# A change to a kernel

A Trainium2 kernel in raw Bass. Each change is traced through the code before it is run; then its result is given, and at the end why.

## The inputs

From the reference program:

~~~python
kernel_name = 'mk_seq_preln_d2_jaxref_r8_92dc67'
~~~

The reference program's inputs, by name, type and shape:

~~~text
L0_attn_x: float32 [8, 512, 128]
L0_attn_wq: float32 [128, 128]
L0_attn_wk: float32 [32, 128]
L0_attn_wv: float32 [32, 128]
L0_attn_wo: float32 [128, 128]
L0_ffn_router_w: float32 [128, 8]
L0_ffn_router_b: float32 [8]
L0_ffn_w1: float32 [8, 128, 1024]
L0_ffn_w2: float32 [8, 512, 128]
L1_attn_W_q: float32 [128, 128]
L1_attn_W_dkv: float32 [128, 32]
L1_attn_W_uk: float32 [32, 128]
L1_attn_W_uv: float32 [32, 128]
L1_attn_W_o: float32 [128, 128]
L1_attn_ln_gamma: float32 [32]
L1_attn_ln_beta: float32 [32]
L1_ffn_gate_w: float32 [8, 128]
L1_ffn_gate_b: float32 [8]
L1_ffn_w1: float32 [8, 128, 512]
L1_ffn_b1: float32 [8, 512]
L1_ffn_w2: float32 [8, 512, 128]
L1_ffn_b2: float32 [8, 128]
~~~

## The kernel

This version passes the check below. Parts that the changes do not touch are left out, as marked.

~~~python
import concourse.bass as bass
from concourse import mybir
from contextlib import ExitStack
from dataclasses import dataclass, field
F32 = mybir.dt.float32
BF16 = mybir.dt.bfloat16
I32 = mybir.dt.int32
ALU = mybir.AluOpType
ACT = mybir.ActivationFunctionType
AX = mybir.AxisListType.X
P = 128
BATCHES, SEQ, DIM = 8, 512, 128
QT = SEQ // P
TILES = BATCHES * QT
HEADS, HD = 16, 8
HALF_HEADS = HEADS // 2
KV0 = 4
LATENT = 32
EXPERTS = 8
FFN = 512
FCH = FFN // P
HALVES = 2
GB = BATCHES // HALVES
GT = GB * QT
TOPK = (1, 2)
SLOTS = tuple(GT * k + EXPERTS - 1 for k in TOPK)
MAXSLOTS = max(SLOTS)
EPS = 1e-5
SCALE = float(HD) ** -0.5
NEG = -3.0e38
VW = HD + 1
CW = 32
VROW = HEADS * VW + CW - VW
GROUPS = 6
RUNS_OF_Q = ((0, 3, 0, 0), (3, 2, 1, 0), (5, 1, 2, 0))
RUNS_OF_K = ((0, 3, 0, 1), (3, 2, 0, 1), (5, 1, 0, 0))
PAIRS = HEADS // 2
HALF_PAIRS = PAIRS // 2
ROWS = GROUPS * HD
MAXROWS = ROWS + 3
STACKS = 2
UNITS = (((0, 0, 0),), ((1, 0, 0),),
         ((0, 1, 0), (0, 3, 384)), ((1, 1, 0), (1, 3, 384)),
         ((0, 2, 0), (1, 2, 256)))
MASKS = {1: (2, SEQ, (0,)), 3: (2, SEQ, (0, 384)), 4: (1, 256, (0,))}
MASKS_A_QUAD = 4
C_ID, C_FIRST, C_ONE, C_RANK, C_THR, C_SLOT, C_HALF = 0, 128, 256, 264, 272, 288, 328
C_ALL = 332
M_UP, M_LOW, M_MASK_UP, M_MASK_LOW, M_TRI, MASK_COLS = 0, 128, 256, 384, 448, 576
PAIR_OF_ONES = 1.0 + 0x3F80 / 2.0 ** 23
BEHIND = 2
EXPD = 10
MAX_UNITS = sum(-(-HALF_PAIRS // (QT // (t + 1))) for t in range(QT))
FILL_SLOTS = 8
FILLS = (10.0, 11.0, 12.0, 13.0, 85.0, 95.0, 105.0, 115.0, 125.0, 135.0)
FIRST_PREP, FIRST_SCORES = 8.0, 76.0
AHEAD = (72.0, 82.0)
LAG = 3.0
LENGTHS = (37.0,) * 4 + (45.0,) * 4 + (50.0,) * 4 + (50.0,) * 4
GAP = 20.0
HURRY = (30.0,30.0)
SCATTER = ((1.8, 1.2), (1.4, 1.0))
EXPERTS_AFTER = ((6.0, 6.0), (60.0, 6.0))
SLOT = ((2.6,2.6),(4.2,2.4))
COMBINE = ((1.6, 2.0), (2.0, 1.0))
W1_COLS = (2 * FFN, FFN + FCH + DIM)
W1_RING = (4, 6)
OUT_GROUP = 2
W1_AHEAD = 10.0
DMA = 16
@dataclass
class Use:
    bank: int
    needs: list
    after: int
# ... lines 76 to 89 left out
def heads_a_bank(t):
    return SEQ // ((t + 1) * P)
class Timetable:
    def __init__(self):
        self.steps = []
    def put(self, at, kind, layer=0, b=0, x=None, y=None):
        self.steps.append(Step(kind, layer, b, x, y, at))
    def prep(self, layer, b, at, free):
        def put(after, *step):
            self.put(at + after, step[0], layer, b, *step[1:])
        put(0.0, "stats", "xn")
# ... lines 101 to 131 left out
    def maxima(self, layer, b, f, at, each):
        for t in range(QT):
            for p0 in range(0, HALF_PAIRS, heads_a_bank(t)):
                self.put(at, "max", layer, b, f, (t, p0))
                at += each
        at += 2.2
        for kind, after in (("m_hi", 0.0), ("m_mid", 1.8), ("m_park", 3.0), ("m_load", 5.2)):
            self.put(at + after, kind, layer, b, f)
        return at + 9.0
    def core(self, layer, b, at, each):
        for quad in range(4):
            for u in range(len(UNITS)):
                self.put(at, "score", layer, b, quad, u)
                at += each
            self.put(at + LAG - 1.5, "values", layer, b, quad, 0)
            self.put(at + LAG, "values", layer, b, quad, 1)
            self.put(at + LAG + 3.4, "normalise", layer, b, quad)
        at += LAG + 3.4
        self.put(at + 2.6, "turn_ctx", layer, b)
        self.put(at + 4.4, "project", layer, b)
        return at + 7.0
    def after(self, layer, b, at):
        last = b % GB == GB - 1
        if last:
            at -= HURRY[layer]
        self.put(at, "stats", layer, b, "half")
        self.put(at + 3.6, "norm", layer, b, "half")
        self.put(at + 5.6, "turn", layer, b, "half")
        self.put(at + 8.0, "logits", layer, b)
        if last:
            self.put(at + 10.0, "route", layer, b // GB)
            self.put(at + 11.0, "choose", layer, b // GB)
            self.put(at + 15.0 + 3.0 * layer, "places", layer, b // GB)
        return at + 23.0 + 4.0 * layer
    def scatter(self, layer, g, x, at, each):
        for t in range(QT * x, QT * x + QT):
            for k in range(TOPK[layer]):
                self.put(at, "scatter", layer, g, x, (t, k))
                at += each
        return at
    def combine(self, layer, g, x, at, each):
        for t in range(QT * x, QT * x + QT):
            for k in range(TOPK[layer]):
                self.put(at, "combine", layer, g, x, (t, k))
                at += each
        if layer == 1:
            self.put(at, "store", layer, g, x)
        return at
# ... lines 180 to 192 left out
def schedule():
# ... lines 194 to 196 left out
    for n, at in enumerate(FILLS):
        table.put(at, "fill", x=n)
    starts, end = [], 0.0
    for n, length in enumerate(LENGTHS):
        layer, b = n // BATCHES, n % BATCHES
        at = starts[-1] + LENGTHS[n - 1] + (GAP if n == BATCHES else 0.0) if n else FIRST_SCORES
# ... lines 203 to 211 left out
        else:
            each = min(length, LENGTHS[n - 1]) / 2 / MAX_UNITS
            table.maxima(layer, b, 0, at - MAX_UNITS * each - 11.0, each)
            table.maxima(layer, b, 1, at - 11.0, each)
        done = table.core(layer, b, at, length / 4 / len(UNITS))
        if layer == 0:
            for e in range(2):
                table.put(at + 2.0 + 16.0 * e, "load_expert", b // GB, 2 * (b % GB) + e)
        chosen = table.after(layer, b, done)
        if b % GB == GB - 1:
            g = b // GB
            for x in range(GB):
                chosen = table.scatter(layer, g, x, chosen, SCATTER[layer][g])
            end = table.experts(layer, g, max(chosen + EXPERTS_AFTER[layer][g], end + 12.0), SLOT[layer][g])
            at = end + 9.0
            for x in range(GB):
                at = table.combine(layer, g, x, at, COMBINE[layer][g])
    return sorted(table.steps, key=lambda s: s.at)
PARTS = {
    "set_ones": (("dve", 3.4),), "load_rest": (("sp", 10.0),), "fill": (("sp", 0.6),), "load_expert": (("sp", 0.5),),
    "stats": (("dve", 2.0), ("pool", 1.1)), "norm": (("pool", 1.7),), "turn": (("pe", 0.5), ("act", 0.6)),
    "q0": (("pe", 0.9), ("act", 0.6), ("dve", 0.7)), "kv0": (("pe", 0.8), ("act", 0.8), ("dve", 0.3)),
    "lat": (("pe", 0.5), ("act", 0.3)), "lat_turn": (("pe", 0.4), ("act", 0.6)), "v1": (("pe", 0.9), ("act", 0.6)),
    "rotate": (("pe", 0.9), ("dve", 0.7)), "sum": (("pool", 1.3),), "hi": (("act", 0.6), ("dve", 0.7)),
    "mid": (("act", 0.6), ("pool", 1.0)), "park": (("sp", 1.5),), "stacks": (("sp", 2.0),),
    "max": (("pe", 0.5), ("dve", 1.15)), "m_hi": (("pe", 0.2), ("act", 0.3), ("dve", 0.3)), "m_mid": (("act", 0.3), ("pool", 0.4)),
    "m_park": (("sp", 0.5),), "m_load": (("sp", 1.0),),
    "score": (("pe", 0.5), ("act", 1.0), ("pool", 0.65)), "values": (("pe", 1.1), ("act", 0.6)),
    "normalise": (("pe", 0.5), ("dve", 0.9)), "turn_ctx": (("pe", 0.5), ("act", 0.6)), "project": (("pe", 0.9), ("dve", 0.7)),
    "logits": (("pe", 0.3), ("dve", 0.2)), "route": (("dve", 1.0), ("act", 0.4)), "choose": (("dve", 6.0),),
    "places": (("pe", 0.2), ("dve", 9.0)), "scatter": (("pool", 1.0),), "fetch_w1": (("sp", 0.5),), "fetch": (("sp", 0.5),),
    "turn_rows": (("pe", 0.5), ("act", 0.6)), "first": (("pe", 1.8), ("act", 0.6), ("dve", 1.4)),
    "second": (("pe", 0.9), ("dve", 0.3), ("sp", 0.5)), "combine": (("pool", 1.0), ("dve", 0.4)), "store": (("sp", 0.5),)}
PARTS_L1 = {"first": (("pe", 0.9), ("act", 1.4)), "choose": (("dve", 11.0),), "places": (("pe", 0.2), ("dve", 11.0))}
LANDS = {"load_rest": 8.0, "fill": 5.0, "load_expert": 5.0, "park": 2.8, "stacks": 4.6, "m_park": 1.8, "m_load": 2.0, "scatter": 2.4,
         "fetch_w1": 4.6, "fetch": 3.0, "second": 2.4, "combine": 2.5}
RING_OF = {kind: "misc" for kind in ("turn", "q0", "kv0", "lat", "rotate", "lat_turn", "v1", "m_hi", "normalise", "values", "turn_ctx",
                                     "project", "logits", "places", "turn_rows", "second")}
RING_OF.update({kind: "pairs" for kind in ("max", "score", "first")})
RINGS = {"misc": (6, 7), "pairs": (0, 2, 4)}
NOT_BEFORE = ("set_ones", "load_rest", "fill", "load_expert")
XT_KINDS = ("turn", "turn_ctx")
HAND_OVER = 0.2
LATE = float("inf")
class Plan:
    def __init__(self):
        self.steps = schedule()
        self.place = {(s.kind, s.layer, s.b, s.x, s.y): s for s in self.steps}
        self.orders = {engine: [] for engine in ("pe", "act", "dve", "pool", "sp")}
        self.users = {"xt": [], "small": []}
        number = {}
        for s in self.steps:
            s.n = number.get(s.kind, 0)
            number[s.kind] = s.n + 1
        self.by_kind = {kind: self.numbered(kind) for kind in number}
        self.rings_by_number()
        self.make_orders()
        self.fill_banks()
    def parts(self, s):
        parts = (PARTS_L1 if s.layer else PARTS).get(s.kind) or PARTS[s.kind]
        if s.kind == "values":
            return parts if s.y else parts[:1]
        if s.kind == "score":
            return tuple((e, us * len(MASKS[s.y][2]) if e == "pool" else us) for e, us in parts if e != "pool" or s.y in MASKS)
        if s.kind == "second" and s.x % OUT_GROUP != OUT_GROUP - 1 and s.x != SLOTS[s.layer] - 1:
            return parts[:2]
        if s.kind == "stacks" and s.layer == 0:
            return (("sp", 3.0),)
        return parts
    def rings_by_number(self):
        turn_of = {}
        for s in self.steps:
            name, size = {"score": ("expd", EXPD), "fetch": ("fetch", 2), "turn_rows": ("turn_rows", 2), "first": ("first", 2),
                          "second": ("out", 3), "fetch_w1": (f"w1{s.layer}", W1_RING[s.layer]), "combine": ("gathered", 4)
                          }.get(s.kind, (None, 1))
            if name and (s.kind != "second" or s.x % OUT_GROUP == 0):
                k = turn_of.get(name, 0)
                s.slot, s.turn = k % size, k // size
                turn_of[name] = k + 1
    def before(self, s, n):
        return self.by_kind[s.kind][s.n - n] if s.n >= n else None
    def users_of_xt(self, s):
        if s.kind == "turn_ctx":
            return [self.of("project", s.layer, s.b)]
        if s.x == "half":
            return [self.of("logits", s.layer, s.b)]
        if s.layer == 0:
            return [self.of("q0", 0, s.b), self.of("kv0", 0, s.b)]
        return [self.of("lat", 1, s.b), self.of("rotate", 1, s.b, "q", 1)]
    def needs(self, s, engine):
        of, layer, b, x, y = self.of, s.layer, s.b, s.x, s.y
        n = layer * BATCHES + b
        def at(kind, k, *rest):
            return (self.of(kind, k // BATCHES, k % BATCHES, *rest),) if k >= 0 else ()
        def done(engine, *steps):
            return [(step, engine) for step in steps if step]
# ... lines 308 to 327 left out
        if s.kind in ("q0", "kv0"):
# ... lines 329 to 335 left out
        if s.kind in ("lat", "rotate") and x != "k" and engine == "pe":
# ... lines 337 to 339 left out
        if s.kind == "lat_turn":
            if engine == "pe":
                return done("pool", of("norm", 1, b, "lat"))
            return done("pe", of("v1", 1, b - 1), of("rotate", 1, b - 1, "k", 1)) if b else []
        if s.kind == "v1":
            return done("act", of("lat_turn", 1, b)) if engine == "pe" else done("pe", *at("values", n - 3, 3, 1))
        if s.kind == "rotate":
            if engine == "pe":
                return done("act", of("lat_turn", 1, b))
            split = ("mid", 1, b, "q") if x == "k" else ("mid", layer if b else 0, b - 1 if b else BATCHES - 1, "k")
            return done("pool", of(*split))
        if s.kind == "sum":
            return done("dve", of("rotate", 1, b, x, 1))
        if s.kind == "hi":
            return done("pool", of("sum", 1, b, x)) + done("sp", *at("park", n - 1, x)) if engine == "act" else []
        if s.kind == "mid" and engine == "act":
            return done("dve", of("hi", 1, b, x) if layer else of("q0" if x == "q" else "kv0", 0, b))
        if s.kind == "park":
            return done("pool", of("mid", layer, b, x)) + done("sp", *at("stacks", n - 2, 0), *at("stacks", n - 2, 1))
        if s.kind == "stacks":
            out = done("sp", of("park", layer, b, "q"), of("park", layer, b, "k")) + done("pe", *at("score", n - 2, 2 * x + 1, len(UNITS) - 1))
            return out + (done("dve", of("set_ones", 0, 0, 1)) if n == 1 else [])
        if s.kind == "max":
            if engine == "pe":
                return done("sp", of("stacks", layer, b, x))
            return done("pe", *at("m_hi", n - 1, x))
        if s.kind == "m_hi":
            if engine == "pe":
                return done("dve", of("max", layer, b, x, (QT - 1, HALF_PAIRS - 1)))
            return done(*(("sp", self.of_maximum(s, "m_park")) if engine == "act" else ("pool", self.of_maximum(s, "m_mid"))))
        if s.kind == "m_mid" and engine == "act":
            return done("dve", of("m_hi", layer, b, x))
        if s.kind == "m_park":
            return done("pool", of("m_mid", layer, b, x)) + done("sp", *at("m_load", n - 1, x))
        if s.kind == "m_load":
            return done("sp", of("m_park", layer, b, x), of("stacks", layer, b, x))
        if s.kind == "score":
            if engine == "pe":
                return done("sp", of("m_load", layer, b, x // 2))
# ... lines 379 to 451 left out
    def of_maximum(self, s, kind):
        return self.by_kind[kind][s.n - 1] if s.n else None
    def route_before(self, s):
        k = 2 * s.layer + s.b // GB - 1
        return [(self.of("choose", k // 2, k % 2), "dve")] if k >= 0 and s.b % GB == 0 else []
    def last_combine(self, layer, g):
        return self.of("combine", layer, g, GB - 1, (GT - 1, TOPK[layer] - 1))
    def last_first(self, s):
        return self.of("first", s.layer, s.b, min(4 * s.x + 3, SLOTS[s.layer] - 1))
    def make_orders(self):
        free = dict.fromkeys(self.orders, 0.0)
        bank_free = {bank: 0.0 for ring in RINGS.values() for bank in ring}
        queues, at_part, number, halves = {}, {}, {}, {}
        for s in self.steps:
            at_part[id(s)] = 0
            queues.setdefault((self.parts(s)[0][0], s.kind, s.x if s.kind in ("stats", "norm", "turn") else None), []).append(s)
        heads = dict.fromkeys(queues, 0)
        known = {}
        def ready(s, engine, k):
            if (id(s), k) not in known:
                at = s.at if s.kind in NOT_BEFORE else 0.0
                if k:
                    at = max(at, s.done[self.parts(s)[k - 1][0]] + HAND_OVER)
                for step, by in self.needs(s, engine):
                    if by not in step.done:
                        return LATE
                    at = max(at, step.done[by] + HAND_OVER)
                known[id(s), k] = at
            at = known[id(s), k]
            if s.kind in XT_KINDS and engine == "act" and len(self.users["xt"]) >= 3:
                for step in self.users_of_xt(self.users["xt"][-3]):
                    at = max(at, step.done.get("pe", LATE) + HAND_OVER)
            if s.kind == "stats" and engine == "dve" and len(self.users["small"]) >= 2:
                old = self.users["small"][-2]
                at = max(at, self.of("norm", old.layer, old.b, old.x).done.get("pool", LATE))
            if engine == "pe" and s.kind in RING_OF and not (s.kind == "values" and s.y) and not (s.kind == "first" and s.layer and s.x % 2):
                at = max(at, min(bank_free[bank] for bank in RINGS[RING_OF[s.kind]]) + HAND_OVER)
            return at
        left = sum(len(self.parts(s)) for s in self.steps)
        while left:
            best = None
            for (engine, kind, x), queue in queues.items():
                k = heads[engine, kind, x]
                if k == len(queue):
                    continue
                s = queue[k]
                at = max(ready(s, engine, at_part[id(s)]), free[engine])
                key = (at, s.at)
                if at < LATE and (best is None or key < best[0]):
                    best = (key, (engine, kind, x), s)
            (at, _), name, s = best
            engine, k, parts = name[0], at_part[id(s)], self.parts(s)
            heads[name] += 1
            left -= 1
            at_part[id(s)] += 1
            us = parts[k][1]
            free[engine] = at + us
            s.done[engine] = at + us + (LANDS.get(s.kind, 0.0) if engine == "sp" or (engine == "pool" and s.kind in ("scatter", "combine")) else 0.0)
            self.orders[engine].append(s)
            if k + 1 < len(parts):
                follow = (parts[k + 1][0], s.kind, "follows")
                queues.setdefault(follow, []).append(s)
                heads.setdefault(follow, 0)
            if k == 0 and s.kind in ("stats", "norm", "turn"):
                s.n = number.get(s.kind, 0)
                number[s.kind] = s.n + 1
            if s.kind in XT_KINDS and engine == "act":
                self.users["xt"].append(s)
                n = len(self.users["xt"]) - 1
                s.slot, s.turn = n % 3, n // 3
            if s.kind == "stats" and engine == "dve":
                self.users["small"].append(s)
                s.slot = s.n % 2
            self.take_bank(s, engine, at + us, bank_free, halves)
    def take_bank(self, s, engine, at, bank_free, halves):
        if s.kind not in RING_OF:
            return
        ring = RINGS[RING_OF[s.kind]]
        if engine == "pe":
            if s.kind == "values" and s.y:
                s.uses = self.of("values", s.layer, s.b, s.x, 0).uses
            elif s.kind == "first" and s.layer and s.x % 2:
                s.uses = [(self.of("first", 1, s.b, s.x - 1).uses[0][0] + 1, 1)]
# ... lines 535 to 545 left out
    def fill_banks(self):
        self.read_out, self.told, self.inside = [0] * 8, [0] * 8, [None] * 8
        for s in self.orders["pe"]:
            if s.kind == "values" and s.y:
                s.uses = self.of("values", s.layer, s.b, s.x, 0).uses
            else:
                s.uses = [self.fill(bank, s.kind != "values", banks) for bank, banks in s.uses]
    def fill(self, bank, told, banks):
        self.read_out[bank] += 1
        self.told[bank] += told
        use = Use(bank, [], self.read_out[bank], self.told[bank])
        for i in range(bank, bank + banks):
            if self.inside[i] and (self.inside[i].bank, self.inside[i].after) not in use.needs:
                use.needs.append((self.inside[i].bank, self.inside[i].after))
            self.inside[i] = use
        return use
    def order(self, engine):
        return self.orders[engine]
    def of(self, kind, layer=0, b=0, x=None, y=None):
        return self.place[kind, layer, b, x, y]
    def numbered(self, kind):
        return sorted((s for s in self.steps if s.kind == kind), key=lambda s: s.n)
def two_layers(nc, d):
    with ExitStack() as ctx:
        def sb(name, shape, dt=F32):
            return ctx.enter_context(nc.sbuf_tensor(name, shape, dt))
        def sem(name):
            return ctx.enter_context(nc.semaphore(name))
        def sems(name, n):
            return [sem(f"{name}{i}") for i in range(n)]
        plan = Plan()
        of = plan.of
        X = sb("X", [P, TILES, DIM])
# ... lines 579 to 598 left out
        values = [sb(f"values{i}", [P, QT, VROW]) for i in range(3)]
# ... lines 600 to 609 left out
        xt = [sb(f"xn_t{i}", [P, SEQ]) for i in range(3)]
# ... lines 611 to 623 left out
        logits = sb("logits", [P, GT, EXPERTS])
        R = [sb(f"route{i}", [P, GT, EXPERTS]) for i in range(6)]
# ... lines 626 to 634 left out
        psum = ctx.enter_context(nc.psum_tensor("psum", [P, 8, SEQ], F32))
        bank = [psum[:, i, :] for i in range(8)]
        def dram(name, shape, dt=F32):
            return nc.dram_tensor(name, shape, dt, kind="Internal").ap()
# ... lines 639 to 664 left out
        REST_LOADED = 15 * DMA
        W2_LOADED = EXPERTS * DMA
        ZERO_FILLED = len(FILLS) * DMA
        def batch_of(s):
            return s.layer * BATCHES + s.b
        def stack_of(s):
            return batch_of(s) % STACKS
        def stack_turn(s):
            return batch_of(s) // STACKS + 1
        def split_of(s):
            return {"q0": "q", "kv0": "k"}.get(s.kind, s.x)
        def parks_done(s):
            done = 0
            for k in range(stack_of(s), batch_of(s) + 1, STACKS):
                done += DMA * 3
            return done
        def stacks_done(name, k):
            return sum(4 * DMA if name == "k" and j < BATCHES else 2 * DMA for j in range(k % STACKS, k + 1, STACKS))
        def scores_of_earlier(s):
            k = batch_of(s) - STACKS
            return of("score", k // BATCHES, k % BATCHES, 2 * s.x + 1, len(UNITS) - 1)
        xt_users = plan.users["xt"]
        max_parks = plan.numbered("m_park")
        turns, firsts, seconds = (plan.numbered(kind) for kind in ("turn_rows", "first", "second"))
        def values_ready(layer, b):
            if layer == 0:
                return values_in, b + 1
            u = of("v1", 1, b).uses[0]
            return read[u.bank], u.after
        def values_used(layer, b):
            k = layer * BATCHES + b - 3
            return of("values", k // BATCHES, k % BATCHES, 3, 1).n // 2 + 1 if k >= 0 else 0
        def kv_of(layer, h):
            return h // (HEADS // KV0) if layer == 0 else h
        def k_of(layer, pair):
            return pair // (PAIRS // KV0) if layer == 0 else pair
        def rows_of_group(layer, q):
            return min(4, SLOTS[layer] - 4 * q)
        slots_in_order = [[(layer, g, x) for g in range(HALVES) for x in range(SLOTS[layer])] for layer in range(2)]
        def rows_sent(layer, g, x):
            return DMA * QT * (g + 1) if layer == 0 else DMA * QT * (HALVES + 2 * (g + 1))
        def gathers_made(layer, g, x):
            return of("combine", layer, g, x, (QT * x + QT - 1, TOPK[layer] - 1)).n + 1
        def stores_made(layer, g):
            out = [0, 0, 0]
            for s in plan.steps:
                if s.kind == "second" and s.x % OUT_GROUP == 0 and (s.layer, s.b) <= (layer, g):
                    out[s.slot] += DMA
            return out
        def fetches_made(layer, g):
            out = [0, 0]
            for s in plan.steps:
                if s.kind == "fetch" and (s.layer, s.b) <= (layer, g):
                    out[s.slot] += DMA
            return out
        block = ctx.enter_context(nc.Block())
        @block.sync
        def _(sp):
            def load_batch(b):
                sp.dma_start(X[:, QT * b:QT * b + QT, :], d["x"].rearrange("b (t p) d -> b p t d", p=P)[b]).then_inc(x_loaded[b], DMA)
# ... lines 725 to 730 left out
            for s in plan.order("sp"):
# ... lines 732 to 751 left out
                elif s.kind == "park":
                    out, parts = parts_out[s.x, i], parts_of[s.x][:, :, :]
                    sp.wait_ge(lo_made, s.n + 1)
                    if stack_turn(s) > 1:
                        for f in range(2):
                            sp.wait_ge(stacked[s.x, i, f], stacks_done(s.x, batch_of(s) - STACKS))
                    for row, rows, first, step in (RUNS_OF_Q if s.x == "q" else RUNS_OF_K):
                        if s.x == "k" and s.layer == 0:
# ... lines 760 to 763 left out
                elif s.kind == "stacks":
                    f = s.x
                    for name in "kq":
                        sp.wait_ge(parked[name, i], parks_done(Step("park", s.layer, s.b, name)))
                    if stack_turn(s) == 1:
                        sp.wait_ge(ones_set, 2 * (i + 1))
# ... lines 770 to 794 left out
                elif s.kind == "m_load":
                    f = s.x
                    sp.wait_ge(max_parked[f], DMA * (batch_of(s) + 1))
                    for k in range(2):
                        sp.dma_start(q_stack[i][64 * k + ROWS:64 * k + MAXROWS, f * HALF_PAIRS:(f + 1) * HALF_PAIRS, :],
# ... lines 800 to 843 left out
            for s in plan.numbered("store")[-1:]:
                sp.wait_ge(out_stored, DMA * BATCHES)
            for slot, value in enumerate(stores_made(1, 1)):
                sp.wait_ge(stored[slot], value)
# ... lines 848 to 850 left out
        def _(pool):
            for i in range(3):
                pool.memset(values[i][:, :, :], 1.0).then_inc(values_set, 1)
            pool.memset(gathered[0][:, :], 0.0).then_inc(zeroed, 1)
            pool.wait_ge(consts_loaded, 2 * DMA)
            for s in plan.order("pool"):
# ... lines 857 to 888 left out
                elif s.kind == "mid":
                    n = P if s.layer == 0 and s.x == "k" else SEQ
                    pool.wait_ge(mid_made, s.n + 1)
                    parts, rest = parts_of[s.x], rest_of[s.layer, s.x]
                    pool.tensor_tensor(parts[:, 2, 0:n], rest[:, 0:n], parts[:, 1, 0:n], ALU.subtract).then_inc(lo_made, 1)
                elif s.kind == "sum":
                    u = of("rotate", 1, s.b, s.x, 1).uses[0]
# ... lines 896 to 909 left out
                elif s.kind == "scatter":
                    g, x, (t, k) = s.b, s.x, s.y
                    if t == QT * x and k == 0:
                        pool.wait_ge(placed, s.layer * HALVES + g + 1)
                        pool.wait_ge(normed, of("norm", s.layer, g * GB + x, "half").n + 1)
                        if s.layer == 0:
                            pool.wait_ge(zero_filled, ZERO_FILLED)
# ... lines 917 to 931 left out
        def _(pe):
            def room(u):
                for n, value in u.needs:
                    pe.wait_ge(read[n], value)
# ... lines 936 to 938 left out
            for s in plan.order("pe"):
                layer, b, i = s.layer, s.b, stack_of(s)
                u = s.uses[0] if s.uses else None
                if s.kind == "turn":
                    src = xn[:, :, :] if s.x == "xn" else xn_half[:, QT * (b % GB):QT * (b % GB) + QT, :]
                    pe.wait_ge(normed, of("norm", layer, b, s.x).n + 1)
                    room(u)
                    for t in range(QT):
                        ins = pe.transpose(bank[u.bank][:, t * P:(t + 1) * P], src[:, t, :], ident)
                    ins.then_inc(full[u.bank], 1)
                elif s.kind == "q0":
# ... lines 950 to 952 left out
                    room(u)
                    pe.matmul(bank[u.bank], wq0[:, :], xt[x.slot][:, :]).then_inc(full[u.bank], 1)
                elif s.kind == "kv0":
                    src = xt[of("turn", 0, b, "xn").slot]
# ... lines 957 to 979 left out
                elif s.kind == "lat_turn":
                    pe.wait_ge(normed, of("norm", 1, b, "lat").n + 1)
                    room(u)
                    for t in range(QT):
# ... lines 984 to 992 left out
                elif s.kind == "max":
                    f, (t, p0) = s.x, s.y
                    width, n = (t + 1) * P, heads_a_bank(t)
                    if t == 0 and p0 == 0:
                        for name in "qk":
                            pe.wait_ge(stacked[name, i, f], stacks_done(name, batch_of(s)))
                    room(u)
                    both = [(bank[u.bank + k], slice(64 * k, 64 * k + 64), slice(64 * k, 64 * k + ROWS)) for k in range(2)]
# ... lines 1001 to 1017 left out
                elif s.kind == "score":
                    quad = s.x
                    if s.y == 0:
                        pe.wait_ge(stacked["m", i, quad // 2], 2 * DMA * stack_turn(s))
                    room(u)
                    for n, (x, j, off) in enumerate(UNITS[s.y]):
# ... lines 1024 to 1029 left out
                elif s.kind == "values":
                    quad = s.x
                    units = [of("score", layer, b, quad, n) for n in range(len(UNITS))]
                    place = {(x, j): (expd[units[n].slot], off) for n, unit in enumerate(UNITS) for x, j, off in unit}
                    pe.wait_ge(masked, MASKS_A_QUAD * (s.n // 2) + (MASKS_A_QUAD if s.y else 1))
                    if s.y == 0:
                        if quad == 0:
                            pe.wait_ge(*values_ready(layer, b))
                        room(u)
                    for j in ((0,), (1, 2, 3))[s.y]:
                        for c in range(4):
                            p, off = place[c // 2, j]
                            col = kv_of(layer, 4 * quad + c) * VW
                            ins = pe.matmul(bank[u.bank][CW * c:CW * c + CW, j * P:SEQ], values[b % 3][:, j, col:col + CW],
                                            p[:, c % 2, off:off + SEQ - j * P], start=(j == 0), stop=(j == QT - 1))
                    if s.y:
                        ins.then_inc(values_made, 1)
                elif s.kind == "normalise":
                    v = of("values", layer, b, s.x, 1).uses[0]
                    pe.wait_ge(read[v.bank], v.after)
                    room(u)
                    for t in range(QT):
                        ins = pe.transpose(bank[u.bank][:, t * P:(t + 1) * P], ctx_raw[:, t * P:(t + 1) * P], ident)
                    ins.then_inc(full[u.bank], 1)
                elif s.kind == "turn_ctx":
                    v = of("normalise", layer, b, 3).uses[0]
                    pe.wait_ge(read[v.bank], v.after)
                    room(u)
                    for t in range(QT):
                        ins = pe.transpose(bank[u.bank][:, t * P:(t + 1) * P], ctx_n[:, t, :], ident)
                    ins.then_inc(full[u.bank], 1)
                elif s.kind == "project":
                    x = of("turn_ctx", layer, b)
                    pe.wait_ge(read[x.uses[0].bank], x.uses[0].after)
# ... lines 1064 to 1116 left out
        def _(act):
            def copy(out, in_):
                return act.activation(out, in_, ACT.Copy)
            act.wait_ge(values_set, 3)
            act.wait_ge(consts_loaded, 2 * DMA)
            for s in plan.order("act"):
                layer, b, i = s.layer, s.b, stack_of(s)
                u = s.uses[0] if s.uses else None
                if s.kind in XT_KINDS:
                    act.wait_ge(full[u.bank], u.filled)
                    if s.turn:
                        for user in plan.users_of_xt(xt_users[3 * (s.turn - 1) + s.slot]):
                            v = user.uses[0]
                            act.wait_ge(full[v.bank], v.filled)
                    copy(xt[s.slot][:, :], bank[u.bank]).then_inc(read[u.bank], 1)
                elif s.kind in ("q0", "kv0", "hi"):
                    n, src = SEQ, exact[:, :]
                    if s.kind == "hi":
                        act.wait_ge(summed, s.n + 1)
                    else:
                        act.wait_ge(full[u.bank], u.filled)
                        src = bank[u.bank]
                    if s.kind == "kv0":
                        n, src = P, bank[u.bank][:, 0:P]
                        if values_used(0, b):
                            act.wait_ge(values_made, values_used(0, b))
                        copy(values[b % 3][:, :, 0:KV0 * VW].rearrange("p t (g w) -> p t g w", w=VW)[:, :, :, 0:HD],
                             bank[u.bank][:, P:2 * P].rearrange("p (t g d) -> p t g d", t=QT, g=KV0)).then_inc(values_in, 1)
                    x = split_of(s)
                    if batch_of(s):
                        before = Step("park", (batch_of(s) - 1) // BATCHES, (batch_of(s) - 1) % BATCHES, x)
                        act.wait_ge(parked[x, stack_of(before)], parks_done(before))
                    copy(parts_of[x][:, 0, 0:n], src).then_inc(hi_made, 1)
                elif s.kind == "mid":
                    n = P if layer == 0 and s.x == "k" else SEQ
                    if layer == 0:
                        v = of("q0" if s.x == "q" else "kv0", 0, b).uses[0]
                        act.wait_ge(read[v.bank], v.after)
                    else:
                        act.wait_ge(rest_made, of("hi", 1, b, s.x).n + 1)
                    copy(parts_of[s.x][:, 1, 0:n], rest_of[layer, s.x][:, 0:n]).then_inc(mid_made, 1)
                elif s.kind == "lat":
                    act.wait_ge(full[u.bank], u.filled)
                    if b:
                        v = of("lat_turn", 1, b - 1).uses[0]
                        act.wait_ge(full[v.bank], v.filled)
                    copy(lat_n[:, :, :], bank[u.bank][:, 0:QT * LATENT].rearrange("p (t n) -> p t n", t=QT)).then_inc(read[u.bank], 1)
                elif s.kind == "lat_turn":
                    act.wait_ge(full[u.bank], u.filled)
                    if b:
                        for user in (of("v1", 1, b - 1), of("rotate", 1, b - 1, "k", 1)):
                            v = user.uses[0]
                            act.wait_ge(full[v.bank], v.filled)
                    copy(lat_t[:, :], bank[u.bank][0:LATENT, :]).then_inc(read[u.bank], 1)
                elif s.kind == "v1":
                    act.wait_ge(full[u.bank], u.filled)
                    act.wait_ge(values_made, values_used(1, b))
                    copy(values[b % 3][:, :, 0:HEADS * VW].rearrange("p t (h w) -> p t h w", w=VW)[:, :, :, 0:HD],
                         bank[u.bank].rearrange("p (t h d) -> p t h d", t=QT, h=HEADS)).then_inc(read[u.bank], 1)
                elif s.kind == "m_hi":
                    act.wait_ge(full[u.bank], u.filled)
                    if s.n:
                        before = max_parks[s.n - 1]
                        act.wait_ge(max_parked[before.x], DMA * (batch_of(before) + 1))
                    copy(max_parts[:, 0, :], bank[u.bank][0:HALF_HEADS * QT, 0:P]).then_inc(max_hi, 1)
                elif s.kind == "m_mid":
                    v = of("m_hi", layer, b, s.x).uses[0]
                    act.wait_ge(read[v.bank], v.after)
                    copy(max_parts[:, 1, :], max_rest[:, :]).then_inc(max_mid, 1)
                elif s.kind == "score":
                    if s.n >= EXPD and s.y == 0:
                        act.wait_ge(values_made, (s.n - EXPD) // len(UNITS) + 1)
                    act.wait_ge(full[u.bank], u.filled)
                    act.activation(expd[s.slot], psum[:, u.bank:u.bank + 2, :], ACT.Exp, scale=SCALE).then_inc(read[u.bank], 1)
                elif s.kind == "values":
                    act.wait_ge(values_made, s.n // 2 + 1)
                    if s.n // 2:
                        v = plan.numbered("normalise")[s.n // 2 - 1].uses[0]
                        act.wait_ge(full[v.bank], v.filled)
                    copy(ctx_raw[:, :], bank[u.bank]).then_inc(read[u.bank], 1)
                elif s.kind == "route":
                    act.wait_ge(route_begun, s.n + 1)
                    act.activation(R[1][:, :, :], R[0][:, :, :], ACT.Exp).then_inc(route_exp, 1)
                elif s.kind == "turn_rows":
# ... lines 1201 to 1204 left out
                    n = rows_of_group(layer, s.x) * P
                    copy(rows_t[s.slot][:, 0:n], bank[u.bank][:, 0:n]).then_inc(read[u.bank], 1)
                elif s.kind == "first" and layer == 0:
                    act.wait_ge(full[u.bank], u.filled)
# ... lines 1209 to 1223 left out
        def _(dve):
            made = [0]
            def settle(ins):
                made[0] += 1
                ins.then_inc(settled, 1)
                dve.wait_ge(settled, made[0])
            def tt(out, a, b, op):
                return dve.tensor_tensor(out, a, b, op)
            def reduce(out, in_, op, negate=False):
                return dve.tensor_reduce(out=out, in_=in_, axis=AX, op=op, negate=negate)
            def set_ones(i):
                for k in range(2):
                    dve.memset(k_stack[i][64 * k + 32:64 * k + 64, :, :].bitcast(F32), PAIR_OF_ONES).then_inc(ones_set, 1)
# ... lines 1237 to 1240 left out
            for s in plan.order("dve"):
# ... lines 1242 to 1245 left out
                elif s.kind == "stats":
# ... lines 1247 to 1261 left out
                    if s.n >= 2:
                        before = plan.numbered("stats")[s.n - 2]
                        dve.wait_ge(normed, of("norm", before.layer, before.b, before.x).n + 1)
                    for t in range(QT):
                        ins = dve.bn_stats(st[:, t, :], src[:, t, :])
# ... lines 1267 to 1271 left out
                elif s.kind in ("q0", "kv0", "hi"):
# ... lines 1273 to 1281 left out
                    if s.kind == "hi":
                        tt(rest, exact[:, :], hi, ALU.subtract).then_inc(rest_made, 1)
                    else:
                        tt(rest, bank[u.bank][:, 0:n], hi, ALU.subtract).then_inc(read[u.bank], 1)
                elif s.kind == "rotate":
                    if s.y == 0:
                        dve.wait_ge(lo_made, 2 * BATCHES + 2 * b + (s.x == "k"))
                        if s.n:
                            dve.wait_ge(summed, s.n // 2)
                    dve.wait_ge(full[u.bank], u.filled)
                    tt(rot[s.y][:, :], bank[u.bank], (cos_t, sin_t)[s.y][:, :], ALU.mult).then_inc(read[u.bank], 1)
                elif s.kind == "max":
# ... lines 1294 to 1299 left out
                    reduce(neg_max[f][:, 2 * p0:2 * (p0 + n), t].rearrange("p (j k) -> p k j", k=2),
                           psum[:, u.bank:u.bank + 2, 0:n * (t + 1) * P].rearrange("p k (j n) -> p k j n", j=n),
                           ALU.max, negate=True).then_inc(read[u.bank], 1)
                elif s.kind == "m_hi":
                    dve.wait_ge(max_hi, s.n + 1)
# ... lines 1305 to 1307 left out
                elif s.kind == "normalise":
# ... lines 1309 to 1318 left out
                    tt(ctx_n[:, :, 32 * quad:32 * quad + 32].rearrange("p t (c d) -> p t c d", c=4), v4[:, :, :, 0:HD],
                       ctx_rec[:, :, :].unsqueeze(3).to_broadcast([P, QT, 4, HD]), ALU.mult).then_inc(read[u.bank], 1)
                elif s.kind == "project":
                    rows = X[:, QT * b:QT * b + QT, :]
# ... lines 1323 to 1331 left out
                elif s.kind == "route":
                    g, shape = b, [P, GT, EXPERTS]
                    m, total, vm = r_small[:, 0, :], r_small[:, 1, :], r_small[:, 3, :]
                    def wide(ap):
                        return ap.unsqueeze(2).to_broadcast(shape)
# ... lines 1337 to 1341 left out
                    settle(reduce(m, logits[:, :, :], ALU.max))
                    tt(R[0][:, :, :], logits[:, :, :], wide(m), ALU.subtract).then_inc(route_begun, 1)
                elif s.kind == "choose":
                    g, shape = b, [P, GT, EXPERTS]
                    m, total, vm = r_small[:, 0, :], r_small[:, 1, :], r_small[:, 3, :]
                    def wide(ap):
                        return ap.unsqueeze(2).to_broadcast(shape)
# ... lines 1349 to 1370 left out
                    def et(ap):
                        return ap.rearrange("p (e t) -> p e t", e=EXPERTS)
# ... lines 1373 to 1435 left out
def constants():
# ... lines 1437 to 1458 left out
    cos_t = np.tile(np.concatenate([cos, cos], 0), (HEADS, 1))
    sin_t = np.tile(np.concatenate([-sin, sin], 0), (HEADS, 1))
    return c, masks, np.ascontiguousarray(cos_t, np.float32), np.ascontiguousarray(sin_t, np.float32)
def kernel(**inputs):
# ... lines 1463 to 1482 left out
    d = {k: nc.dram_tensor(f"in_{k}", v.shape, mybir.dt.from_np(v.dtype), kind="ExternalInput").ap() for k, v in arrays.items()}
    d["out"] = nc.dram_tensor("out_0", (BATCHES, SEQ, DIM), F32, kind="ExternalOutput").ap()
# ... lines 1485 to 1488 left out
~~~

## The check

Each version is built for the chip and then run in the instruction-level simulator with its race detector on. The run must end, and the outputs must be finite and agree with the reference within bounds. A version can fail by a data race, a semaphore race, a deadlock, NaN or inf, wrong values, a read of memory that it has not written, or a refusal by the build. The simulator fills memory that was never written with NaN and refuses most reads of bytes that still belong to an earlier tile. The race detector takes semaphore waits and drains, with what follows from them, as order. Queue order serves between TensorE's matmuls and transposes, except in the row-tile case below; on another engine it does not order a compute instruction's write after an earlier compute instruction's read, whatever the distance. It also counts as data races, when nothing orders them, two engines on one PSUM bank and 32-partition quadrant, reads included; two matmuls from different row tiles of one tiling mode into one bank and quadrant; and two Pool instructions in which different Q7 cores both read or both write the same 16 partitions, the cores being counted from each operand's start partition. A wait on an engine's compute instruction covers its earlier compute instructions. Most reads of SBUF or PSUM bytes last written under another tensor's name are refused, padding included.

## Change 1, to the kernel above

~~~diff
--- before.py
+++ after.py
@@ -56,11 +56,11 @@
 FIRST_PREP, FIRST_SCORES = 8.0, 76.0
 AHEAD = (72.0, 82.0)
 LAG = 3.0
-LENGTHS = (37.0,) * 4 + (45.0,) * 4 + (50.0,) * 4 + (50.0,) * 4
-GAP = 20.0
-HURRY = (30.0,30.0)
+LENGTHS = (36.0,) * 4 + (44.0,) * 8 + (38.0,) * 4
+GAP = 0.0
+HURRY = ((30.0, 30.0), (0.0, 30.0))
 SCATTER = ((1.8, 1.2), (1.4, 1.0))
-EXPERTS_AFTER = ((6.0, 6.0), (60.0, 6.0))
+EXPERTS_AFTER = ((6.0, 6.0), (40.0, 6.0))
 SLOT = ((2.6,2.6),(4.2,2.4))
 COMBINE = ((1.6, 2.0), (2.0, 1.0))
 W1_COLS = (2 * FFN, FFN + FCH + DIM)
@@ -153,7 +153,7 @@
     def after(self, layer, b, at):
         last = b % GB == GB - 1
         if last:
-            at -= HURRY[layer]
+            at -= HURRY[layer][b // GB]
         self.put(at, "stats", layer, b, "half")
         self.put(at + 3.6, "norm", layer, b, "half")
         self.put(at + 5.6, "turn", layer, b, "half")
@@ -229,20 +229,21 @@
     return sorted(table.steps, key=lambda s: s.at)
 PARTS = {
     "set_ones": (("dve", 3.4),), "load_rest": (("sp", 10.0),), "fill": (("sp", 0.6),), "load_expert": (("sp", 0.5),),
-    "stats": (("dve", 2.0), ("pool", 1.1)), "norm": (("pool", 1.7),), "turn": (("pe", 0.5), ("act", 0.6)),
-    "q0": (("pe", 0.9), ("act", 0.6), ("dve", 0.7)), "kv0": (("pe", 0.8), ("act", 0.8), ("dve", 0.3)),
-    "lat": (("pe", 0.5), ("act", 0.3)), "lat_turn": (("pe", 0.4), ("act", 0.6)), "v1": (("pe", 0.9), ("act", 0.6)),
-    "rotate": (("pe", 0.9), ("dve", 0.7)), "sum": (("pool", 1.3),), "hi": (("act", 0.6), ("dve", 0.7)),
-    "mid": (("act", 0.6), ("pool", 1.0)), "park": (("sp", 1.5),), "stacks": (("sp", 2.0),),
-    "max": (("pe", 0.5), ("dve", 1.15)), "m_hi": (("pe", 0.2), ("act", 0.3), ("dve", 0.3)), "m_mid": (("act", 0.3), ("pool", 0.4)),
+    "stats": (("dve", 1.6), ("pool", 1.1)), "norm": (("pool", 1.7),), "turn": (("pe", 0.55), ("act", 0.52)),
+    "q0": (("pe", 0.9), ("act", 0.52), ("dve", 0.62)), "kv0": (("pe", 1.1), ("act", 0.45), ("dve", 0.22)),
+    "lat": (("pe", 0.8), ("act", 0.2)), "lat_turn": (("pe", 0.6), ("act", 0.52)), "v1": (("pe", 1.2), ("act", 0.52)),
+    "rotate": (("pe", 0.95), ("dve", 0.62)), "sum": (("pool", 1.3),), "hi": (("act", 0.55), ("dve", 0.75)),
+    "mid": (("act", 0.55), ("pool", 1.1)), "park": (("sp", 1.5),), "stacks": (("sp", 2.0),),
+    "max": (("pe", 0.35), ("dve", 1.15)), "m_hi": (("pe", 0.2), ("act", 0.2), ("dve", 0.2)), "m_mid": (("act", 0.25), ("pool", 0.45)),
     "m_park": (("sp", 0.5),), "m_load": (("sp", 1.0),),
-    "score": (("pe", 0.5), ("act", 1.0), ("pool", 0.65)), "values": (("pe", 1.1), ("act", 0.6)),
-    "normalise": (("pe", 0.5), ("dve", 0.9)), "turn_ctx": (("pe", 0.5), ("act", 0.6)), "project": (("pe", 0.9), ("dve", 0.7)),
-    "logits": (("pe", 0.3), ("dve", 0.2)), "route": (("dve", 1.0), ("act", 0.4)), "choose": (("dve", 6.0),),
-    "places": (("pe", 0.2), ("dve", 9.0)), "scatter": (("pool", 1.0),), "fetch_w1": (("sp", 0.5),), "fetch": (("sp", 0.5),),
-    "turn_rows": (("pe", 0.5), ("act", 0.6)), "first": (("pe", 1.8), ("act", 0.6), ("dve", 1.4)),
-    "second": (("pe", 0.9), ("dve", 0.3), ("sp", 0.5)), "combine": (("pool", 1.0), ("dve", 0.4)), "store": (("sp", 0.5),)}
-PARTS_L1 = {"first": (("pe", 0.9), ("act", 1.4)), "choose": (("dve", 11.0),), "places": (("pe", 0.2), ("dve", 11.0))}
+    "score": (("pe", 0.27), ("act", 0.95), ("pool", 0.65)), "values": (("pe", 1.2), ("act", 0.52)),
+    "normalise": (("pe", 0.5), ("dve", 0.5)), "turn_ctx": (("pe", 0.55), ("act", 0.52)), "project": (("pe", 1.1), ("dve", 0.62)),
+    "logits": (("pe", 0.8), ("dve", 0.15)), "route": (("dve", 0.6), ("act", 0.3)), "choose": (("dve", 3.6),),
+    "places": (("pe", 0.2), ("dve", 5.2)), "scatter": (("pool", 1.0),), "fetch_w1": (("sp", 0.5),), "fetch": (("sp", 0.5),),
+    "turn_rows": (("pe", 0.5), ("act", 0.52)), "first": (("pe", 1.8), ("act", 0.52), ("dve", 1.35)),
+    "second": (("pe", 0.9), ("dve", 0.24), ("sp", 0.5)), "combine": (("pool", 1.0), ("dve", 0.35)), "store": (("sp", 0.5),)}
+PARTS_L1 = {"first": (("pe", 0.9), ("act", 1.2)), "choose": (("dve", 6.8),), "places": (("pe", 0.2), ("dve", 6.4))}
+PARTS_MAX = ((("pe", 0.55), ("dve", 1.15)), (("pe", 0.38), ("dve", 1.15)), (("pe", 0.25), ("dve", 0.88)), (("pe", 0.3), ("dve", 1.15)))
 LANDS = {"load_rest": 8.0, "fill": 5.0, "load_expert": 5.0, "park": 2.8, "stacks": 4.6, "m_park": 1.8, "m_load": 2.0, "scatter": 2.4,
          "fetch_w1": 4.6, "fetch": 3.0, "second": 2.4, "combine": 2.5}
 RING_OF = {kind: "misc" for kind in ("turn", "q0", "kv0", "lat", "rotate", "lat_turn", "v1", "m_hi", "normalise", "values", "turn_ctx",
@@ -252,6 +253,7 @@
 NOT_BEFORE = ("set_ones", "load_rest", "fill", "load_expert")
 XT_KINDS = ("turn", "turn_ctx")
 HAND_OVER = 0.2
+TURNED = 0.5
 LATE = float("inf")
 class Plan:
     def __init__(self):
@@ -269,8 +271,10 @@
         self.fill_banks()
     def parts(self, s):
         parts = (PARTS_L1 if s.layer else PARTS).get(s.kind) or PARTS[s.kind]
+        if s.kind == "max":
+            return PARTS_MAX[s.y[0]]
         if s.kind == "values":
-            return parts if s.y else parts[:1]
+            return (("pe", 1.45), *parts[1:]) if s.y else (("pe", 0.95),)
         if s.kind == "score":
             return tuple((e, us * len(MASKS[s.y][2]) if e == "pool" else us) for e, us in parts if e != "pool" or s.y in MASKS)
         if s.kind == "second" and s.x % OUT_GROUP != OUT_GROUP - 1 and s.x != SLOTS[s.layer] - 1:
@@ -478,9 +482,9 @@
                     at = max(at, step.done[by] + HAND_OVER)
                 known[id(s), k] = at
             at = known[id(s), k]
-            if s.kind in XT_KINDS and engine == "act" and len(self.users["xt"]) >= 3:
+            if s.kind in XT_KINDS and engine == "pe" and len(self.users["xt"]) >= 3:
                 for step in self.users_of_xt(self.users["xt"][-3]):
-                    at = max(at, step.done.get("pe", LATE) + HAND_OVER)
+                    at = max(at, step.done.get("pe", LATE) - TURNED)
             if s.kind == "stats" and engine == "dve" and len(self.users["small"]) >= 2:
                 old = self.users["small"][-2]
                 at = max(at, self.of("norm", old.layer, old.b, old.x).done.get("pool", LATE))
@@ -515,7 +519,7 @@
             if k == 0 and s.kind in ("stats", "norm", "turn"):
                 s.n = number.get(s.kind, 0)
                 number[s.kind] = s.n + 1
-            if s.kind in XT_KINDS and engine == "act":
+            if s.kind in XT_KINDS and engine == "pe":
                 self.users["xt"].append(s)
                 n = len(self.users["xt"]) - 1
                 s.slot, s.turn = n % 3, n // 3
@@ -1040,7 +1044,7 @@
                         for c in range(4):
                             p, off = place[c // 2, j]
                             col = kv_of(layer, 4 * quad + c) * VW
-                            ins = pe.matmul(bank[u.bank][CW * c:CW * c + CW, j * P:SEQ], values[b % 3][:, j, col:col + CW],
+                            ins = pe.matmul(bank[u.bank][CW * c:CW * c + CW, j * P:SEQ], values[batch_of(s) % 3][:, j, col:col + CW],
                                             p[:, c % 2, off:off + SEQ - j * P], start=(j == 0), stop=(j == QT - 1))
                     if s.y:
                         ins.then_inc(values_made, 1)
@@ -1140,7 +1144,7 @@
                         n, src = P, bank[u.bank][:, 0:P]
                         if values_used(0, b):
                             act.wait_ge(values_made, values_used(0, b))
-                        copy(values[b % 3][:, :, 0:KV0 * VW].rearrange("p t (g w) -> p t g w", w=VW)[:, :, :, 0:HD],
+                        copy(values[batch_of(s) % 3][:, :, 0:KV0 * VW].rearrange("p t (g w) -> p t g w", w=VW)[:, :, :, 0:HD],
                              bank[u.bank][:, P:2 * P].rearrange("p (t g d) -> p t g d", t=QT, g=KV0)).then_inc(values_in, 1)
                     x = split_of(s)
                     if batch_of(s):
@@ -1171,7 +1175,7 @@
                 elif s.kind == "v1":
                     act.wait_ge(full[u.bank], u.filled)
                     act.wait_ge(values_made, values_used(1, b))
-                    copy(values[b % 3][:, :, 0:HEADS * VW].rearrange("p t (h w) -> p t h w", w=VW)[:, :, :, 0:HD],
+                    copy(values[batch_of(s) % 3][:, :, 0:HEADS * VW].rearrange("p t (h w) -> p t h w", w=VW)[:, :, :, 0:HD],
                          bank[u.bank].rearrange("p (t h d) -> p t h d", t=QT, h=HEADS)).then_inc(read[u.bank], 1)
                 elif s.kind == "m_hi":
                     act.wait_ge(full[u.bank], u.filled)
~~~

### Trace

1. The diff in order.
   - Timing constants: `LENGTHS`, `GAP` 20 to 0, `HURRY` becomes a pair per layer, `EXPERTS_AFTER[1][0]` 60 to 40. These move the `at` keys only.
   - `after`: index `HURRY[layer][b // GB]`.
   - `PARTS`, `PARTS_L1`, new `PARTS_MAX`, new `TURNED`: modelled durations that decide the per-engine orders.
   - `parts`: `max` by `s.y[0]`, `values` by `s.y`.
   - `ready`: the `xt` gate moves from the ACT part to the PE part and allows `- TURNED`.
   - Registration in `users["xt"]`, with `slot` and `turn`, moves from ACT to PE order.
   - `values[b % 3]` becomes `values[batch_of(s) % 3]` in PE `values`, ACT `kv0` and ACT `v1`.
   No buffer, shape, semaphore or emitted wait is added or removed.

2. Index legality. `b // GB` with GB = 4 gives 0 for b = 0..3 and 1 for b = 4..7; each `HURRY` row has two entries. `LENGTHS` is 4 + 8 + 4 = 16, as before. A `max` step is put with `y = (t, p0)`, so `PARTS_MAX[s.y[0]]` takes t = 0..3 of four entries. Every entry still names `pe` then `dve`, so the first engine that keys the queue is unchanged. `values` gives one PE part for y = 0 and PE plus ACT for y = 1, as before. `batch_of` is defined in `two_layers` before the blocks and `s` is the loop variable in all three places.

3. `xt` slots, planner side. Could step n take a slot whose old readers come later in PE order? In `ready`, with three or more entries, `users["xt"][-3]` is n-3 when n is being considered. `step.done.get("pe", LATE) - TURNED` is infinity minus 0.5 for an unplaced user, still infinity, and the loop demands `at < LATE`. So the PE part of n is appended only after every PE user of n-3 is already in `orders["pe"]`. Subtracting 0.5 lowers a start estimate, but `free[engine]` keeps it behind the user. First trips: n = 0, 1, 2 have no gate and get slots 0, 1, 2 with turn 0; n = 3 gets slot 0, turn 1.

4. `xt` slots, emitted side. ACT for n = 3 waits on `full[v.bank] >= v.filled` for users of `xt_users[3 * (1 - 1) + 0]` = entry 0, exactly the former occupant of slot 0. For n = 40: slot 1, turn 13, entry 3 * 12 + 1 = 37 = n-3. The last follows the same formula. The list is now in PE order, and slot, turn and lookup all derive from it, so they agree. Suspicion: ACT may take `turn` and `turn_ctx` in another order than PE; could ACT write n before n-3? The write of n waits for the matmuls of n-3's users, and those depend on ACT's copy of n-3 in the planner's dependencies. The PE part of n was placed after those users, hence after that ACT part was placed, so n-3 is also earlier in ACT order. The write-after-read is ordered by the `full` wait, and TensorE matmuls complete in program order as the Trainium skill's tensor engine page states.

5. Can that wait hang? ACT at n needs n-3's users on PE; these are before n's own transposes on PE. Those users need ACT's copy of n-3, earlier on ACT. The dependency runs backward in both orders. The former placement allowed a transpose to hold one of the misc banks 6, 7 while ACT waited for users yet to be issued; the new gate takes the bank later. No cycle arises here.

6. Could the planner itself find nothing ready (`best` None)? Take a layer 1 `turn` xn of batch n: its slot is held until `lat` and `rotate` q. `rotate` on DVE needs `mid` k of n-1; `hi` of n-1 needs `park` of n-2; that needs `stacks` of n-4, which needs `score` of n-6. `v1` of n-1 needs `values` of n-4. Preparation runs 72 or 82 ahead with batches 36 to 44 long, so about two batches: a blocked `turn_ctx` belongs to roughly n-2, later than n-4 and n-6. The chain does not return to it on the printed lines. `prep` and part of the needs are left out.

7. `values` slots. n = layer * 8 + b. Writes: layer 0 b = 0..7 use 0,1,2,0,1,2,0,1; layer 1 b = 0 is n = 8, slot 2; n = 9 slot 0; n = 15 slot 0. The writer waits `values_made >= values_used(layer, b)`, whose k = n-3: for n = 8, k = 5, slot 2; for n = 9, k = 6, slot 0; for n = 15, k = 12, slot 0. So the wait names the exact previous reader. With the old `b % 3`, n = 8 wrote slot 0, last read by batch 6, while waiting for batch 5; that mismatch mattered more with a smaller gap and is now gone. The reader uses the same index, so writer and reader agree; `values_ready` still gives `values_in` of b + 1 or the read count of `v1`.

8. The ones columns. Each slot is memset to 1.0 over [QT, 167]. `kv0` writes columns 0..7 of each 9-wide head for 4 heads, `v1` the same for 16. Column 8 of each stays 1.0 in any slot, and a `CW` = 32 read from col 135 ends at 167. No unwritten bytes.

9. Orders tied to counters. `values` y = 0 and y = 1 alternate because quads lie 9 to 11 apart and the two differ by 1.5, so `s.n // 2` holds. `max`: MAX_UNITS is 1 + 2 + 4 + 4 = 11. With length 44, f = 1 of a batch spans at-11 to at+11, its last step at +9; the next f = 0 begins at at+44-22-11 = +11. For n = 12: start11 + 44 - 19 - 11 = +14, after +9. `m_hi` therefore still alternates f = 0, 1.

10. Layer crossing. `prep(0,7)` and `prep(1,0)` were 55 apart if both use `AHEAD` directly, and are now 34. Does `lo_made >= 16 + 2b` still mean layer 0's sixteen splits are finished? That holds if layer 0's `mid` steps all precede layer 1's; layer 1 must first pass `rotate`, `sum`, `hi`. The exact offsets are left out, but 34 is close to the in-layer spacing of 36.

11. Half steps. `HURRY` 30 against spacing 36 puts b = 3 after b = 2 by 6; layer 1's last, with 38, by 8. Group 0 of layer 1 is now unhurried, at its natural place. `logits` of a group's first batch waits for the former `choose` through `route_before`. The guards on `xn_half` between scatters and later norms are left out.

12. Bank use still comes from `fill_banks` over the final PE order, so `needs`, `filled` and `after` are recomputed. No bank gains an unguarded reader.

13. Weighing: the riskiest new access is ACT's copy into `xt[s.slot]`, closed by `act.wait_ge(full[v.bank], v.filled)` for entry n-3; next is `v1` into slot 2 at n = 8, closed by `values_used`. What remains is a left-out wait that leaned on the old spacing, which would show as a data race. The forecast is a pass.

Verdict before the run: it passes the check (chance of passing: 79 in 100).

### Result

The version failed with a data race.

~~~text
RaceCondition: Single-core race (core 0)
WRITE(k_stack1) without proper synchronization with prior op READ(k_stack1) which is PE instruction #3350, but this WRITE is only synchronized with PE instructions through #3305. The current op is SDMA packets on HWDGE queue of SP (qSPDynamicHW) engines 0,1,2,3,4,5,6,7,8,9,10,11,12,13,14,15 (#308 on engine 0).
Prior Instruction I-9560 :  PE Matmult wait:S[bank_read0]>=126 out=[dt.float32@psum_set:[[4096, 128], [1, 512]]] in=[dt.bfloat16@q_stack1_set+3584:[[4096, 51], [1, 512]], dt.bfloat16@k_stack1_set+1536:[[4096, 51], [1, 128]]] start_tensor_calc=True stop_tensor_calc=True tile_size=(64, 128) tile_position=(0, 0) 
Current Instruction I-855 :  SP DMACopy wait:S[bank_full4]>=117 out=[dt.bfloat16@k_stack1_set:[[4096, 48], [512, 4], [1, 512]]] in=[dt.bfloat16@k_parts1_set:[[512, 48], [49152, 4], [1, 512]]] queue=qSPDynamicHW mode=Copy oob_is_err=True cce_op=AluOpType.bypass single_packet=False ant_dge_precooked=True  update:S[k_stacked10]+=16
~~~

## Trying a fix

The message sets an SP copy into `k_stack1`, 48 rows by 4 blocks of 512 and counted on `k_stacked10`, against PE #3350; its wait `bank_full4` >= 117 covers PE only through #3305. #3350 reads `k_stack1`+1536 and `q_stack1`+3584, blocks 3 and 7. `k_of` gives block 3 for pair 7 only in layer 0, so this is quad 3. The write is likely layer 1's half 0, filling blocks 0 to 3, while `scores_of_earlier` names quad `2 * s.x + 1` = 1. Layer 0 keeps all its keys in blocks 0 to 3, so quads 2 and 3 still read there. The shorter spacing with `GAP` at 0 lets the refill run that early. A repair must make both halves wait for quad 3 when layer 1 first refills a stack, in the emitted wait and in `needs`, so that SP order stays feasible. Restoring `GAP` would only hide it.

~~~diff
--- before.py
+++ after.py
@@ -362,5 +362,6 @@
             return done("pool", of("mid", layer, b, x)) + done("sp", *at("stacks", n - 2, 0), *at("stacks", n - 2, 1))
         if s.kind == "stacks":
-            out = done("sp", of("park", layer, b, "q"), of("park", layer, b, "k")) + done("pe", *at("score", n - 2, 2 * x + 1, len(UNITS) - 1))
+            quad = 3 if layer and b < STACKS else 2 * x + 1
+            out = done("sp", of("park", layer, b, "q"), of("park", layer, b, "k")) + done("pe", *at("score", n - STACKS, quad, len(UNITS) - 1))
             return out + (done("dve", of("set_ones", 0, 0, 1)) if n == 1 else [])
         if s.kind == "max":
@@ -687,5 +688,6 @@
         def scores_of_earlier(s):
             k = batch_of(s) - STACKS
-            return of("score", k // BATCHES, k % BATCHES, 2 * s.x + 1, len(UNITS) - 1)
+            quad = 3 if s.layer and k < BATCHES else 2 * s.x + 1
+            return of("score", k // BATCHES, k % BATCHES, quad, len(UNITS) - 1)
         xt_users = plan.users["xt"]
         max_parks = plan.numbered("m_park")
~~~

Batches 8 and 9 now refill half 0 only after quad 3 of batches 6 and 7, whose last score follows every layer 0 read of blocks 0 to 3. Half 1 already had that wait, and `park` waits on both halves, so no new cycle appears; the planner learns the same dependency and replans. No space or count is added. The remaining risk is another left-out wait at the layer crossing that relied on the old spacing. A pass is more likely than not. Chance of passing: 80 in 100.

The patched version passed the check.

The run confirms that naming quad 3 in both places closes the reported race; the patched version was not run on a chip, and neither hunk was run alone. The lines that issue the stack copies and should call `scores_of_earlier` are left out, so that the emitted wait uses this function is inferred; the four blocks written are seen in the message. The patch cures the fault but gives up the overlap of the first two half 0 refills of layer 1 with quads 2 and 3 of batches 6 and 7. "Restoring `GAP` would only hide it" and the blame on `GAP` were not run; the lengths changed too.

## Why change 1 failed

A refill must be ordered after the last reader of the bytes it overwrites, found under the slot map of the layer that filled the buffer; `k_of` changes that map with the layer. The passing kernel has the same hole. There batch 9 started 115 after batch 7, so likely other waits covered quad 3. On a chip the harm is real: the Trainium skill's overview page says engines synchronise only through semaphores.

The trace in hindsight. Step 10, "Layer crossing", is where the search stopped short. It asked only about `lo_made` and never about the stack buffers that both layers share. No step opened `scores_of_earlier`; step 6 cites the stacks-to-score dependency only for progress, without asking which quad it names. Printed code was enough to raise the question, though the copies themselves are left out: its return line beside `k_of`, and `stacks_done`, which treats layer 0's K separately. Starts would have added the urgency: batch 9 came 45 + 20 + 50 = 115 after batch 7 and now comes 44 + 44 = 88.

Step 10's comparison is also off: 36 is the spacing of the early layer 0 batches; those next to the crossing are 44 apart. Step 13 put the remaining risk on left-out waits, though the score that this one waits for is named in printed code. The `xt` and `values` steps are not contradicted by the result.

To carry over. When a change to a timetable brings two layers closer, take each buffer both layers share and check that the refill is ordered, by its own wait or by what follows from others, after the last reader of the bytes it overwrites, found under the earlier layer's slot map and not under the later one's.
